# Final LayerNorm and residual add: per-group pipelining across the Vector, GpSimd and Scalar engines

A Trainium2 kernel in raw Bass, reviewed for correctness before it was run.

## The reference

~~~python
import numpy as np
import jax
import jax.numpy as jnp
def _softmax(x, axis=-1):
    return jax.nn.softmax(x, axis=axis)
def _gelu(x):
    return jax.nn.gelu(x, approximate=True)
def _silu(x):
    return jax.nn.silu(x)
def _sigmoid(x):
    return jax.nn.sigmoid(x)
def _layernorm(x, axis=-1, eps=1e-05):
    m = jnp.mean(x, axis=axis, keepdims=True)
    v = jnp.var(x, axis=axis, keepdims=True)
    return (x - m) / jnp.sqrt(v + eps)
def _scatter_add(tgt, idx, src, axis=0):
    return tgt.at[idx].add(src)
def _segment_sum(src, seg, n):
    return jax.ops.segment_sum(src, seg, n)
kernel_name = 'mk_sandwich_d1_jaxref_r8_d91226'
def setup_inputs(seed: int=0):
    np.random.seed(seed)
    _w = jnp.asarray
    def _L0_attn_setup():
        import jax, jax.numpy as jnp
        import numpy as np
        B, S, E = (4, 256, 128)
        H, KVH = (16, 4)
        D = E // H
        QL, KVL = (64, 32)
        ROPE_BASE = 10000.0
        def _rope(x):
            d = x.shape[-1]
            inv_freq = 1.0 / ROPE_BASE ** (jnp.arange(0, d, 2, dtype=jnp.float32) / d)
            t = jnp.arange(x.shape[1], dtype=jnp.float32)
            freqs = jnp.outer(t, inv_freq)
            cos = jnp.cos(freqs)[None, :, None, :].astype(x.dtype)
            sin = jnp.sin(freqs)[None, :, None, :].astype(x.dtype)
            x1, x2 = (x[..., ::2], x[..., 1::2])
            r1 = x1 * cos - x2 * sin
            r2 = x1 * sin + x2 * cos
            return jnp.stack([r1, r2], axis=-1).reshape(x.shape)
        key = jax.random.key(seed)
        ks = jax.random.split(key, 7)
        s = 0.02
        return {'x': jax.random.normal(ks[0], (B, S, E), dtype=jnp.float32), 'Wqa': jax.random.normal(ks[1], (E, QL), dtype=jnp.float32) * s, 'Wqb': jax.random.normal(ks[2], (QL, E), dtype=jnp.float32) * s, 'Wkva': jax.random.normal(ks[3], (E, KVL), dtype=jnp.float32) * s, 'Wkvb': jax.random.normal(ks[4], (KVL, KVH * D * 2), dtype=jnp.float32) * s, 'Wout': jax.random.normal(ks[5], (E, E), dtype=jnp.float32) * s, 'bout': jax.random.normal(ks[6], (E,), dtype=jnp.float32) * s}
    _L0_attn_in = _L0_attn_setup()
    def _L0_ffn_setup():
        import jax, jax.numpy as jnp
        import numpy as np
        DIM = 128
        DEPTH = 2
        HEADS = 8
        DIM_HEAD = 64
        WINDOW = 64
        INNER = HEADS * DIM_HEAD
        HID = int(DIM * 4 * 2 / 3)
        B, N = (2, 1024)
        QK_SCALE = 8.0
        def shift_token(t):
            t1, t2 = jnp.split(t, 2, axis=-1)
            t2 = jnp.pad(t2, ((0, 0), (1, 0), (0, 0)))[:, :-1]
            return jnp.concatenate([t1, t2], axis=-1)
        def l2norm(t):
            return t / jnp.clip(jnp.linalg.norm(t, axis=-1, keepdims=True), 1e-12)
        def rotate_half(x):
            x1, x2 = jnp.split(x, 2, axis=-1)
            return jnp.concatenate([-x2, x1], axis=-1)
        def rotary_xpos(q, k):
            n = q.shape[-2]
            half_idx = jnp.arange(0, DIM_HEAD, 2, dtype=jnp.float32)
            inv_freq = 1.0 / 10000.0 ** (half_idx / DIM_HEAD)
            t = jnp.arange(n, dtype=jnp.float32)
            freqs = t[:, None] * inv_freq[None, :]
            freqs = jnp.concatenate([freqs, freqs], axis=-1)
            base = (half_idx + 0.4 * DIM_HEAD) / (1.4 * DIM_HEAD)
            power = (t - n // 2) / float(WINDOW // 2)
            scale = base[None, :] ** power[:, None]
            scale = jnp.concatenate([scale, scale], axis=-1)
            cos, sin = (jnp.cos(freqs), jnp.sin(freqs))
            q = q * cos * scale + rotate_half(q) * sin * scale
            k = k * cos / scale + rotate_half(k) * sin / scale
            return (q, k)
        def local_attention(q, k, v):
            b, h, n, d = q.shape
            w = n // WINDOW
            bq = q.reshape(b, h, w, WINDOW, d) * QK_SCALE
            bk = k.reshape(b, h, w, WINDOW, d)
            bv = v.reshape(b, h, w, WINDOW, d)
            def look_around(t):
                p = jnp.pad(t, ((0, 0), (0, 0), (1, 0), (0, 0), (0, 0)))
                return jnp.concatenate([p[:, :, :w], p[:, :, 1:]], axis=3)
            bk, bv = (look_around(bk), look_around(bv))
            bt = jnp.arange(n).reshape(w, WINDOW)
            btp = jnp.pad(bt, ((1, 0), (0, 0)), constant_values=-1)
            btk = jnp.concatenate([btp[:w], btp[1:]], axis=1)
            sim = jnp.einsum('bhwid,bhwjd->bhwij', bq, bk)
            i = bt[:, :, None]
            j = btk[:, None, :]
            mask = (i < j) | (i > j + WINDOW) | (j == -1)
            sim = jnp.where(mask, -jnp.finfo(sim.dtype).max, sim)
            attn = jax.nn.softmax(sim, axis=-1)
            out = jnp.einsum('bhwij,bhwjd->bhwid', attn, bv)
            return out.reshape(b, h, n, d)
        def _layer(x, wqkv, qs, ksc, wo, lg, lb, w1, b1, w2, b2):
            b, n, _ = x.shape
            h = shift_token(x)
            qkv = h @ wqkv
            q, k, v = jnp.split(qkv, 3, axis=-1)
            to_heads = lambda t: t.reshape(b, n, HEADS, DIM_HEAD).transpose(0, 2, 1, 3)
            q, k, v = (to_heads(q), to_heads(k), to_heads(v))
            q = l2norm(q) * qs
            k = l2norm(k) * ksc
            q, k = rotary_xpos(q, k)
            o = local_attention(q, k, v)
            o = o.transpose(0, 2, 1, 3).reshape(b, n, INNER)
            x = x + o @ wo
            h = shift_token(x)
            mu = h.mean(-1, keepdims=True)
            var = h.var(-1, keepdims=True)
            h = (h - mu) / jnp.sqrt(var + 1e-05) * lg + lb
            h = h @ w1 + b1
            a, g = jnp.split(h, 2, axis=-1)
            h = a * jax.nn.gelu(g, approximate=False)
            x = x + h @ w2 + b2
            return x
        key = jax.random.key(seed)
        ks = jax.random.split(key, 6)
        return {'x': jax.random.normal(ks[0], (B, N, DIM), jnp.float32), 'wqkv': jax.random.normal(ks[1], (DEPTH, DIM, 3 * INNER), jnp.float32) * 0.02, 'q_scale': jnp.ones((DEPTH, DIM_HEAD), jnp.float32), 'k_scale': jnp.ones((DEPTH, DIM_HEAD), jnp.float32), 'wo': jax.random.normal(ks[2], (DEPTH, INNER, DIM), jnp.float32) * 0.02, 'ln_g': jnp.ones((DEPTH, DIM), jnp.float32), 'ln_b': jnp.zeros((DEPTH, DIM), jnp.float32), 'w1': jax.random.normal(ks[3], (DEPTH, DIM, 2 * HID), jnp.float32) * 0.02, 'b1': jnp.zeros((DEPTH, 2 * HID), jnp.float32), 'w2': jax.random.normal(ks[4], (DEPTH, HID, DIM), jnp.float32) * 0.02, 'b2': jnp.zeros((DEPTH, DIM), jnp.float32)}
    _L0_ffn_in = _L0_ffn_setup()
    _d = {'L0_attn_x': _L0_attn_in['x'], 'L0_attn_Wqa': _L0_attn_in['Wqa'], 'L0_attn_Wqb': _L0_attn_in['Wqb'], 'L0_attn_Wkva': _L0_attn_in['Wkva'], 'L0_attn_Wkvb': _L0_attn_in['Wkvb'], 'L0_attn_Wout': _L0_attn_in['Wout'], 'L0_attn_bout': _L0_attn_in['bout'], 'L0_ffn_wqkv': _L0_ffn_in['wqkv'], 'L0_ffn_q_scale': _L0_ffn_in['q_scale'], 'L0_ffn_k_scale': _L0_ffn_in['k_scale'], 'L0_ffn_wo': _L0_ffn_in['wo'], 'L0_ffn_ln_g': _L0_ffn_in['ln_g'], 'L0_ffn_ln_b': _L0_ffn_in['ln_b'], 'L0_ffn_w1': _L0_ffn_in['w1'], 'L0_ffn_b1': _L0_ffn_in['b1'], 'L0_ffn_w2': _L0_ffn_in['w2'], 'L0_ffn_b2': _L0_ffn_in['b2']}
    _x0 = _d['L0_attn_x']
    _d['L0_attn_x'] = jax.random.normal(jax.random.fold_in(jax.random.key(seed), 1), (8, 256, 128), dtype=_x0.dtype)
    del _x0
    return _d
def reference(L0_attn_x, L0_attn_Wqa, L0_attn_Wqb, L0_attn_Wkva, L0_attn_Wkvb, L0_attn_Wout, L0_attn_bout, L0_ffn_wqkv, L0_ffn_q_scale, L0_ffn_k_scale, L0_ffn_wo, L0_ffn_ln_g, L0_ffn_ln_b, L0_ffn_w1, L0_ffn_b1, L0_ffn_w2, L0_ffn_b2):
    def _L0_attn_ref(x, Wqa, Wqb, Wkva, Wkvb, Wout, bout):
        import jax, jax.numpy as jnp
        import numpy as np
        B, S, E = (4, 256, 128)
        H, KVH = (16, 4)
        D = E // H
        QL, KVL = (64, 32)
        ROPE_BASE = 10000.0
        def _rope(x):
            d = x.shape[-1]
            inv_freq = 1.0 / ROPE_BASE ** (jnp.arange(0, d, 2, dtype=jnp.float32) / d)
            t = jnp.arange(x.shape[1], dtype=jnp.float32)
            freqs = jnp.outer(t, inv_freq)
            cos = jnp.cos(freqs)[None, :, None, :].astype(x.dtype)
            sin = jnp.sin(freqs)[None, :, None, :].astype(x.dtype)
            x1, x2 = (x[..., ::2], x[..., 1::2])
            r1 = x1 * cos - x2 * sin
            r2 = x1 * sin + x2 * cos
            return jnp.stack([r1, r2], axis=-1).reshape(x.shape)
        b, s, _ = x.shape
        scale = D ** (-0.5)
        q = (x @ Wqa @ Wqb).reshape(b, s, H, D)
        kv = (x @ Wkva @ Wkvb).reshape(b, s, KVH, D, 2)
        k, v = (kv[..., 0], kv[..., 1])
        q = _rope(q)
        k = _rope(k)
        g = H // KVH
        k = jnp.repeat(k, g, axis=2)
        v = jnp.repeat(v, g, axis=2)
        scores = jnp.einsum('bqhd,bkhd->bhqk', q, k) * scale
        causal = jnp.triu(jnp.ones((s, s), dtype=bool), k=1)
        scores = jnp.where(causal[None, None], -jnp.inf, scores)
        w = jax.nn.softmax(scores, axis=-1)
        out = jnp.einsum('bhqk,bkhd->bqhd', w, v).reshape(b, s, E)
        return out @ Wout + bout
    def _L0_ffn_ref(x, wqkv, q_scale, k_scale, wo, ln_g, ln_b, w1, b1, w2, b2):
        import jax, jax.numpy as jnp
        import numpy as np
        DIM = 128
        DEPTH = 2
        HEADS = 8
        DIM_HEAD = 64
        WINDOW = 64
        INNER = HEADS * DIM_HEAD
        HID = int(DIM * 4 * 2 / 3)
        B, N = (2, 1024)
        QK_SCALE = 8.0
        def shift_token(t):
            t1, t2 = jnp.split(t, 2, axis=-1)
            t2 = jnp.pad(t2, ((0, 0), (1, 0), (0, 0)))[:, :-1]
            return jnp.concatenate([t1, t2], axis=-1)
        def l2norm(t):
            return t / jnp.clip(jnp.linalg.norm(t, axis=-1, keepdims=True), 1e-12)
        def rotate_half(x):
            x1, x2 = jnp.split(x, 2, axis=-1)
            return jnp.concatenate([-x2, x1], axis=-1)
        def rotary_xpos(q, k):
            n = q.shape[-2]
            half_idx = jnp.arange(0, DIM_HEAD, 2, dtype=jnp.float32)
            inv_freq = 1.0 / 10000.0 ** (half_idx / DIM_HEAD)
            t = jnp.arange(n, dtype=jnp.float32)
            freqs = t[:, None] * inv_freq[None, :]
            freqs = jnp.concatenate([freqs, freqs], axis=-1)
            base = (half_idx + 0.4 * DIM_HEAD) / (1.4 * DIM_HEAD)
            power = (t - n // 2) / float(WINDOW // 2)
            scale = base[None, :] ** power[:, None]
            scale = jnp.concatenate([scale, scale], axis=-1)
            cos, sin = (jnp.cos(freqs), jnp.sin(freqs))
            q = q * cos * scale + rotate_half(q) * sin * scale
            k = k * cos / scale + rotate_half(k) * sin / scale
            return (q, k)
        def local_attention(q, k, v):
            b, h, n, d = q.shape
            w = n // WINDOW
            bq = q.reshape(b, h, w, WINDOW, d) * QK_SCALE
            bk = k.reshape(b, h, w, WINDOW, d)
            bv = v.reshape(b, h, w, WINDOW, d)
            def look_around(t):
                p = jnp.pad(t, ((0, 0), (0, 0), (1, 0), (0, 0), (0, 0)))
                return jnp.concatenate([p[:, :, :w], p[:, :, 1:]], axis=3)
            bk, bv = (look_around(bk), look_around(bv))
            bt = jnp.arange(n).reshape(w, WINDOW)
            btp = jnp.pad(bt, ((1, 0), (0, 0)), constant_values=-1)
            btk = jnp.concatenate([btp[:w], btp[1:]], axis=1)
            sim = jnp.einsum('bhwid,bhwjd->bhwij', bq, bk)
            i = bt[:, :, None]
            j = btk[:, None, :]
            mask = (i < j) | (i > j + WINDOW) | (j == -1)
            sim = jnp.where(mask, -jnp.finfo(sim.dtype).max, sim)
            attn = jax.nn.softmax(sim, axis=-1)
            out = jnp.einsum('bhwij,bhwjd->bhwid', attn, bv)
            return out.reshape(b, h, n, d)
        def _layer(x, wqkv, qs, ksc, wo, lg, lb, w1, b1, w2, b2):
            b, n, _ = x.shape
            h = shift_token(x)
            qkv = h @ wqkv
            q, k, v = jnp.split(qkv, 3, axis=-1)
            to_heads = lambda t: t.reshape(b, n, HEADS, DIM_HEAD).transpose(0, 2, 1, 3)
            q, k, v = (to_heads(q), to_heads(k), to_heads(v))
            q = l2norm(q) * qs
            k = l2norm(k) * ksc
            q, k = rotary_xpos(q, k)
            o = local_attention(q, k, v)
            o = o.transpose(0, 2, 1, 3).reshape(b, n, INNER)
            x = x + o @ wo
            h = shift_token(x)
            mu = h.mean(-1, keepdims=True)
            var = h.var(-1, keepdims=True)
            h = (h - mu) / jnp.sqrt(var + 1e-05) * lg + lb
            h = h @ w1 + b1
            a, g = jnp.split(h, 2, axis=-1)
            h = a * jax.nn.gelu(g, approximate=False)
            x = x + h @ w2 + b2
            return x
        for l in range(DEPTH):
            x = _layer(x, wqkv[l], q_scale[l], k_scale[l], wo[l], ln_g[l], ln_b[l], w1[l], b1[l], w2[l], b2[l])
        return x
    x = L0_attn_x
    x = x + _layernorm(_L0_attn_ref(_layernorm(x, axis=-1), L0_attn_Wqa, L0_attn_Wqb, L0_attn_Wkva, L0_attn_Wkvb, L0_attn_Wout, L0_attn_bout), axis=-1)
    x = x + _layernorm(_L0_ffn_ref(_layernorm(x, axis=-1), L0_ffn_wqkv, L0_ffn_q_scale, L0_ffn_k_scale, L0_ffn_wo, L0_ffn_ln_g, L0_ffn_ln_b, L0_ffn_w1, L0_ffn_b1, L0_ffn_w2, L0_ffn_b2), axis=-1)
    return x
_drawn_inputs = setup_inputs
def setup_inputs(seed=0):
    import zlib
    import numpy as np
    out = dict(_drawn_inputs(seed))
    spreads = {'L0_ffn_q_scale': (1.0, 0.6),
     'L0_ffn_k_scale': (1.0, 0.6),
     'L0_ffn_ln_g': (1.0, 0.6),
     'L0_ffn_ln_b': (0.0, 0.8),
     'L0_ffn_b1': (0.0, 0.8),
     'L0_ffn_b2': (0.0, 0.8)}
    factors = {'L0_attn_Wqa': 64.0, 'L0_attn_Wqb': 64.0, 'L0_ffn_w1': 7.796, 'L0_ffn_w2': 7.542}
    for name, (base, spread) in spreads.items():
        noise = np.random.default_rng([zlib.crc32(name.encode()), seed]).standard_normal(out[name].shape)
        drawn = base * np.exp(spread * noise) if base else spread * noise
        out[name] = jnp.asarray(drawn.astype(out[name].dtype))
    for name, factor in factors.items():
        out[name] = (out[name] * factor).astype(out[name].dtype)
    return out
~~~

## The kernel before

This version passed the check below.

Parts that the change does not touch are left out, as marked.

~~~python
import numpy as np
import concourse.bass as bass
from concourse import mybir
from contextlib import ExitStack
FP32 = mybir.dt.float32
BF16 = mybir.dt.bfloat16
ALU = mybir.AluOpType
ACT = mybir.ActivationFunctionType
AX = mybir.AxisListType
PARTS = 128
BATCH, SEQ, DIM = 8, 256, 128
TILES = SEQ // PARTS
A_HEADS, A_KV = 16, 4
A_D = DIM // A_HEADS
A_GROUP = A_HEADS // A_KV
A_QL, A_KVL = 64, 32
A_QK = A_HEADS + A_KV
A_SCALE = A_D ** -0.5
SPLIT = 3
A_STACK = SPLIT * SPLIT * A_D
A_COLS = PARTS // A_GROUP
DEPTH, HEADS, HD = 2, 8, 64
WINDOW = 64
INNER = HEADS * HD
PAIRS = HEADS // 2
QK_SCALE = 8.0
HID = int(DIM * 4 * 2 / 3)
HCH = [(c, min(PARTS, HID - c)) for c in range(0, HID, PARTS)]
NCH = len(HCH)
GROUPS = BATCH // 2
GT = 2 * TILES
EPS = 1e-5
TINY = 1e-24
NEG = -1e30
C_ID = 0
C_MA = C_ID + PARTS
# ... lines 37 to 39 left out
C_RA = C_MB1 + B1K
C_RB = C_RA + 2 * TILES * A_D
C_END = C_RB + 2 * TILES * 2 * HD
def shape_constants():
    f = np.float32
    c = np.zeros((PARTS, C_END), f)
    q = np.arange(PARTS)[:, None]
    k = np.arange(PARTS)[None, :]
    c[:, C_ID:C_MA] = np.eye(PARTS)
    c[:, C_MA:C_MB0] = np.where(k > q, NEG, 0)
    c[:, C_MB0:C_MB1] = np.where((k > q) | (q > k + WINDOW), NEG, 0)
    q1, k1 = q + PARTS, np.arange(B1K)[None, :] + WINDOW
    c[:, C_MB1:C_RA] = np.where((k1 > q1) | (q1 > k1 + WINDOW), NEG, 0)
    t = np.arange(SEQ, dtype=f)
# ... lines 54 to 61 left out
    inv = f(1.0) / f(10000.0) ** (half / f(HD))
    ang = t[:, None] * inv[None, :]
    cos, sin = np.cos(ang), np.sin(ang)
    base = (half + f(0.4 * HD)) / f(1.4 * HD)
    scale = base[None, :] ** ((t - f(SEQ // 2)) / f(WINDOW // 2))[:, None]
    for n, (lo, hi) in enumerate(((cos, cos), (-sin, sin))):
        tab = np.concatenate([lo, hi], 1)
        both = np.stack([tab * np.tile(scale, 2), tab / np.tile(scale, 2)], 1).astype(f)
# ... lines 70 to 72 left out
ONE = 1
# ... lines 74 to 84 left out
def build_program(nc, a, out):
    ctx = ExitStack()
    with ctx:
        def sb(name, shape, dt=FP32):
            return ctx.enter_context(nc.sbuf_tensor(name, shape, dt))
        def pb(name, shape, dt=FP32):
            return ctx.enter_context(nc.psum_tensor(name, shape, dt))
        def sem(name):
            return ctx.enter_context(nc.semaphore(name))
# ... lines 94 to 102 left out
        mask_b1 = sb("mask_b1", [PARTS, 2, B1K], BF16)
        minus_half = sb("minus_half", [PARTS, 16])
        x_all = sb("x_all", [PARTS, BATCH, TILES, DIM])
        xT = sb("xT", [PARTS, BATCH, SEQ])
# ... lines 107 to 112 left out
        A_W = DIM + 2 * A_KV * A_D
# ... lines 114 to 145 left out
        rs2 = sb("rs2", [PARTS, TILES])
        wqkv = sb("wqkv", [PARTS, 3 * INNER])
        wo = sb("wo", [PARTS, PAIRS, DIM])
        scales = sb("scales", [PARTS, 2, HD])
        tab_c = sb("tab_c", [PARTS, TILES, 2, HD])
        tab_s = sb("tab_s", [PARTS, TILES, 2, HD])
        hT = sb("hT", [PARTS, SEQ])
        sq = sb("sq", [PARTS, TILES, 2, INNER])
        ss = sb("ss", [PARTS, TILES, 2 * HEADS])
        r_qk = sb("r_qk", [PARTS, TILES, 2 * HEADS])
        r_q8 = [sb(f"r_q8{i}", [PARTS, TILES, HEADS]) for i in range(2)]
        rc = sb("rc", [PARTS, TILES, 2, INNER])
        rs = sb("rs", [PARTS, TILES, 2, INNER])
        qkT = [sb(f"qkT{i}", [PARTS, 2, PAIRS, SEQ]) for i in range(2)]
        v_b = [sb(f"v_b{i}", [PARTS, TILES, INNER]) for i in range(2)]
        p_b0 = [sb(f"p_b0{i}", [PARTS, HEADS, PARTS]) for i in range(2)]
        p_b1 = [sb(f"p_b1{i}", [PARTS, HEADS, SEQ]) for i in range(2)]
        mx_b = [sb(f"mx_b{i}", [PARTS, TILES, HEADS]) for i in range(2)]
        nm_b = [sb(f"nm_b{i}", [PARTS, TILES, HEADS]) for i in range(2)]
        sum_b = [sb(f"sum_b{i}", [PARTS, TILES, HEADS]) for i in range(2)]
        inv_b = [sb(f"inv_b{i}", [PARTS, TILES, HEADS]) for i in range(2)]
        pT_b = sb("pT_b", [PARTS, 4, PARTS + SEQ])
        oT_b = sb("oT_b", [PARTS, PAIRS, SEQ])
        w1 = sb("w1", [PARTS, 2 * HID])
        w2 = sb("w2", [PARTS, NCH, DIM])
        b1 = sb("b1", [PARTS, 2, NCH])
        b2 = sb("b2", [PARTS, 1])
        ln_g = sb("ln_g", [PARTS, 1])
        ln_b = sb("ln_b", [PARTS, 1])
        hTf = sb("hTf", [PARTS, 2, SEQ])
        stf = sb("stf", [PARTS, GT, 6])
        mvf = sb("mvf", [PARTS, GT, 2])
        vef = sb("vef", [PARTS, GT])
        rsf = sb("rsf", [PARTS, GT])
        yf = sb("yf", [PARTS, GT, DIM])
        yfT = sb("yfT", [PARTS, GT * PARTS])
        n_heads = NCH * GT * PARTS // SEQ
        gate, act = (pT_k0[:, k * n_heads:(k + 1) * n_heads, :].rearrange("p h q -> p (h q)")
                     .rearrange("p (c n) -> p c n", c=NCH) for k in range(2))
        stl = sb("stl", [PARTS, GROUPS, GT, 6])
        mvl = sb("mvl", [PARTS, GROUPS, GT, 2])
        vel = sb("vel", [PARTS, GROUPS * GT])
        rsl = sb("rsl", [PARTS, GROUPS * GT])
        xl = p_b1[0][:, :, :].rearrange("p h s -> p (h s)").rearrange("p (g t d) -> p g t d", g=GROUPS, t=GT)
        bank = [pb(f"bank{i}", [PARTS, 1024]) for i in range(4)]
        ld_ident, ld_c, ld_x0, ld_x = sem("ld_ident"), sem("ld_c"), sem("ld_x0"), sem("ld_x")
        ld_proj, ld_out = sem("ld_proj"), sem("ld_out")
        ld_att, ld_ffn, ld_m = sem("ld_att"), sem("ld_ffn"), sem("ld_m")
        st_out = sem("st_out")
        names = {}
        def S(name):
            if name not in names:
                names[name] = sem(name)
            return names[name]
        block = ctx.enter_context(nc.Block())
        def plain(eng):
            eng.sem_inc(S("plain"), 1)
        def full(i):
            return bank[i // 2][:, (i % 2) * 512:(i % 2) * 512 + 512]
        USES_Q = [(0, h, 4) for h in range(0, A_HEADS, 4)] + [(1, h, 2) for h in range(0, A_HEADS, 2)]
        NQ = len(USES_Q)
        USES_K = [u for h in range(0, A_HEADS, A_GROUP) for u in ((0, h, 2), (0, h + 2, 2), (1, h, 4))]
        NK = len(USES_K)
        STACKS = [(n, h0, min(8, A_QK - h0)) for h0 in range(0, A_QK, 8) for n in range(TILES)]
        NS = len(STACKS)
        M_LOADS = 16 * SPLIT
        USES_B = [(0, (0, 2, 4, 6)), (0, (1, 3, 5, 7)), (1, (0, 2)), (1, (1, 3)), (1, (4, 6)), (1, (5, 7))]
        NUB = len(USES_B)
        sc_b = [full(2), full(3), full(4)]
        pj = bank[0]
        pt_b = [full(5), full(6)]
        ov_b = full(7)
        def keys_b(qt):
            return PARTS if qt == 0 else B1K
        def p_slice_b(par, qt, h):
            return p_b0[par][:, h, :] if qt == 0 else p_b1[par][:, h, WINDOW:SEQ]
        def done(x, per, first):
            return per * x if first else per * (x - 1)
        lnf = [full(0), full(1)]
        up = [[full(2), full(3)], [full(4), full(5)]]
        down = full(6)
        @block.sync
        def _(e):
            e.dma_start(ident, a["consts"][:, C_ID:C_MA]).then_inc(ld_ident, 16)
# ... lines 230 to 239 left out
            def load_layer(l, first=False):
# ... lines 241 to 248 left out
                if not first:
                    e.wait_ge(S("f_x"), ONE + l * GROUPS)
                    plain(e)
                e.dma_start(w1[:, :], a["L0_ffn_w1"][one, :, :].rearrange("o p n -> p (o n)")).then_inc(ld_ffn, 16)
# ... lines 253 to 270 left out
            with e.Fori(1, DEPTH) as l:
                load_layer(l)
            with e.Fori(0, GROUPS) as g:
                e.wait_ge(S("last_done"), g + 1)
                e.dma_start(out[bass.ds(g * 2, 2), :, :].rearrange("b (t p) d -> p (b t) d", p=PARTS),
                            xl[:, bass.ds(g, 1), :, :].rearrange("p o t d -> p (o t) d")).then_inc(st_out, 16)
            e.wait_ge(st_out, 16 * GROUPS)
        FFN_LOADS = 1 + 3 * NCH + 3
        @block.tensor
        def _(t):
# ... lines 281 to 520 left out
            def b_out(i):
# ... lines 522 to 524 left out
                m.then_inc(S("b_y"), 1)
            def b_step(i, par, one, two, group=None):
                nxt = 1 - par
                last = group is not None
                if one:
                    b_v(i + 1)
# ... lines 531 to 567 left out
            def f_norm_t(i):
                t.wait_ge(S("f_hT"), ONE + i + 1)
                t.wait_ge(S("f_y"), ONE + i)
                for n in range(GT):
                    m = t.transpose(lnf[0][:, n * PARTS:(n + 1) * PARTS], hTf[:, n // TILES, (n % TILES) * PARTS:(n % TILES + 1) * PARTS], ident)
                m.then_inc(S("f_h"), 1)
            def f_back_t(i):
                t.wait_ge(S("f_y"), ONE + i + 1)
                t.wait_ge(S("f_yT"), ONE + i)
                for n in range(GT):
                    m = t.transpose(lnf[1][:, n * PARTS:(n + 1) * PARTS], yf[:, n, :], ident)
                m.then_inc(S("f_ty"), 1)
# ... lines 580 to 612 left out
            with t.Fori(0, DEPTH) as l:
                i0 = l * BATCH
                g0 = l * GROUPS
                t.wait_ge(ld_att, l * 64 + 64)
                t.wait_ge(S("b_masks"), 1)
# ... lines 618 to 637 left out
                plain(t)
                with t.Fori(0, GROUPS - 1) as g:
                    f_body(g0 + g, True)
                f_body(g0 + (GROUPS - 1), False)
            t.wait_ge(S("f_x"), ONE + DEPTH * GROUPS)
            for g in range(GROUPS):
                for n in range(GT):
                    m = t.transpose(full(g)[:, n * PARTS:(n + 1) * PARTS],
                                    xT[:, 2 * g + n // TILES, (n % TILES) * PARTS:(n % TILES + 1) * PARTS], ident)
                m.then_inc(S("last_t"), 1)
        @block.scalar
        def _(s):
# ... lines 650 to 688 left out
            def a_exp(b, u):
# ... lines 690 to 693 left out
                dst = pT_k0[:, h0:h0 + nh, :] if kt == 0 else pT_k1[:, h0:h0 + nh, :]
                s.activation(dst.rearrange("p h q -> p (h q)"), full(2 + u % 2), ACT.Exp, scale=A_SCALE)\
                    .then_inc(S("a_exp"), 1)
            def a_ov(b, k):
# ... lines 698 to 776 left out
            def b_exp(x, par, u, first=False):
# ... lines 778 to 783 left out
                for n, h in enumerate(heads):
                    m = s.activation(p_slice_b(par, qt, h), sc_b[u % 3][:, n * nk:(n + 1) * nk], ACT.Exp,
                                     bias=nm_b[par][:, qt, h:h + 1], scale=r_q8[par][:, qt, h:h + 1],
                                     accum_out=sum_b[par][:, qt, h:h + 1])
                m.then_inc(S("b_exp"), 1)
# ... lines 789 to 820 left out
                    b_exp(i + 1, nxt, 1)
                b_o(i, 1)
                if one:
                    b_exp(i + 1, nxt, 2)
                if two:
                    b_sq(i + 2, 1)
                if one:
                    b_exp(i + 1, nxt, 3)
            def f_gate(i, c):
                h0, n = HCH[c]
                s.wait_ge(S("f_up"), ONE + i * (2 * NCH) + 2 * c + 1)
                s.wait_ge(S("f_act"), ONE + i * NCH)
                s.activation(gate[0:n, c, :], up[0][c % 2][0:n, :], ACT.Gelu, bias=b1[0:n, 1, c:c + 1])\
                    .then_inc(S("f_gate"), 1)
            def f_body(i):
                for c in range(NCH):
                    f_gate(i, c)
            with s.Fori(0, DEPTH) as l:
                i0 = l * BATCH
                s.wait_ge(S("b_zero"), 1)
                s.wait_ge(S("f_x"), ONE + l * GROUPS)
                s.wait_ge(S("a_h0T_out"), ONE + BATCH)
                b_sq(i0, 0, bank[0])
                b_sq(i0, 1, bank[1])
                b_hT(i0 + 1, 1)
                b_v(i0, 0, bank[2], first=True)
                b_sq(i0 + 1, 0, bank[3], back=1)
                b_qkT(i0, 0, 0, first=True)
                b_qkT(i0, 0, 1, first=True)
                b_exp(i0, 0, 0, first=True)
                b_sq(i0 + 1, 1)
                for u in range(1, 4):
                    b_exp(i0, 0, u)
                with s.Fori(0, (BATCH - 2) // 2) as j:
                    b_step(i0 + 2 * j, 2 * j, 0, True, True)
                    b_step(i0 + 2 * j + 1, 2 * j + 1, 1, True, True)
                b_step(i0 + (BATCH - 2), BATCH - 2, 0, True, False)
                b_step(i0 + (BATCH - 1), BATCH - 1, 1, False, False)
                s.wait_ge(ld_ffn, (l + 1) * (16 * FFN_LOADS))
                for g in range(GROUPS):
                    f_body(l * GROUPS + g)
        @block.vector
        def _(v):
            for name in ("a_xn a_rope a_parts a_mx a_mp a_inv a_o a_yin a_ve2 a_h0 b_tab b_ss b_n2 b_rot b_r8 b_scq b_mx b_nm b_inv "
                         "b_p b_pT_dve b_x f_st f_mv f_hT f_ve f_y f_yT f_act f_x").split():
                v.sem_inc(S(name), ONE)
            v.memset(minus_half[:, :], -0.5).then_inc(S("half"), 1)
            own_x = Own(v, S("dve_ax"), 4)
            own_m = Own(v, S("dve_am"), 3)
            own_t = Own(v, S("dve_at"), 7)
            def bcast_heads(x, n, h, d):
                return x.unsqueeze(2).broadcast_to([PARTS, n, h, d])
            def a_stats(k, b0, b1):
                v.wait_ge(ld_x if k else ld_x0, 16)
                for b in range(b0, b1):
                    for n in range(TILES):
                        m = v.bn_stats(st[:, b, n, :], x_all[:, b, n, :])
                m.then_inc(S("a_stat"), 1)
                v.wait_ge(S("a_stat"), 2 * k + 1)
                for b in range(b0, b1):
                    for n in range(TILES):
                        m = v.bn_aggr(mv[:, b, n, :], st[:, b, n, :])
                m.then_inc(S("a_stat"), 1)
                v.wait_ge(S("a_stat"), 2 * k + 2)
                v.tensor_scalar(ve[:, b0:b1, :], mv[:, b0:b1, :, 1], EPS, None, ALU.add).then_inc(S("a_ve"), 1)
            def a_norm(b):
                one = bass.ds(b, 1)
                v.wait_ge(S("a_xnT"), ONE + b)
                for n in range(TILES):
                    m = v.tensor_scalar(xn[:, n, :], x_all[:, one, n, :].rearrange("p o d -> p (o d)"),
                                        mv[:, one, n, 0], rs1[:, one, n], ALU.subtract, ALU.mult)
                m.then_inc(S("a_xn"), 1)
            def a_rope(b, src=full(7)):
                v.wait_ge(S("a_qkv"), ONE + b + 1)
                v.wait_ge(S("a_v"), ONE + b)
                qkv = src[:, 0:TILES * A_W].rearrange("p (t w) -> p t w", t=TILES)
                w = A_QK * A_D
                qk = qkv[:, :, 0:w].rearrange("p t (h d) -> p t h d", d=A_D)
                v.tensor_tensor(rope_c[:, :, :, :], qk, bcast_heads(cos_a, TILES, A_QK, A_D), ALU.mult)
                for k in range(2):
                    v.tensor_tensor(rope_s[:, :, :, k::2], qk[:, :, :, 1 - k::2],
                                    bcast_heads(sin_a[:, :, k::2], TILES, A_QK, A_D // 2), ALU.mult)
                v.tensor_copy(v_new[:, :, :], qkv[:, :, w:A_W]).then_inc(S("a_rope"), 1)
            def a_split(b):
                own_x.begin(b)
                v.wait_ge(S("a_rope"), ONE + b + 1)
                v.wait_ge(S("a_stack"), ONE + b * TILES)
                own_x.step(v.tensor_tensor(rest[:, :, :, :], rope_c[:, :, :, :], rope_s[:, :, :, :], ALU.add))
                for i in range(SPLIT - 1):
                    own_x.step(v.tensor_copy(parts[:, :, :, i, :], rest[:, :, :, :]))
                    last = i == SPLIT - 2
                    m = v.tensor_tensor(parts[:, :, :, i + 1, :] if last else rest[:, :, :, :], rest[:, :, :, :],
                                        parts[:, :, :, i, :], ALU.subtract)
                    if last:
                        m.then_inc(S("a_parts"), 1)
# ... lines 916 to 925 left out
            def a_split_m(b):
                own_m.begin(b)
                v.wait_ge(S("a_mx"), ONE + b * NQ + NQ)
                v.wait_ge(S("a_mT"), ONE + b)
                own_m.step(v.tensor_scalar(m_part[:, :, 0, :], mx_a[:, :, :], -1.0, None, ALU.mult))
                own_m.step(v.scalar_tensor_tensor(out=m_left[:, :, :], in0=mx_a[:, :, :], scalar=-1.0,
                                                  in1=m_part[:, :, 0, :], op0=ALU.mult, op1=ALU.subtract))
                own_m.step(v.tensor_copy(m_part[:, :, 1, :], m_left[:, :, :]))
                v.tensor_tensor(m_part[:, :, 2, :], m_left[:, :, :], m_part[:, :, 1, :], ALU.subtract)\
                    .then_inc(S("a_mp"), 1)
            def a_o(b):
# ... lines 937 to 941 left out
                v.tensor_tensor(o_a[:, :, :].rearrange("p t (h d) -> p t h d", d=A_D), both[:, :, :, 0:A_D],
                                inv_a[:, :, :].unsqueeze(3).broadcast_to([PARTS, TILES, A_HEADS, A_D]), ALU.mult)\
                    .then_inc(S("a_o"), 1)
            def a_stats_of(b, k, src):
# ... lines 946 to 951 left out
                own_t.step(m)
                v.tensor_scalar(ve2[:, :], mv2[:, :, 1], EPS, None, ALU.add).then_inc(S("a_ve2"), 1)
            def a_y(b):
                own_t.begin(b)
                v.wait_ge(S("a_y"), ONE + b + 1)
                v.tensor_tensor(y_a[:, :, :], full(4)[:, 0:TILES * DIM].rearrange("p (t d) -> p t d", t=TILES),
                                bout[:, :].unsqueeze(1).broadcast_to([PARTS, TILES, DIM]), ALU.add)\
                    .then_inc(S("a_yin"), 1)
                v.wait_ge(S("a_yin"), ONE + b + 1)
                a_stats_of(b, 0, y_a)
            def a_x1(b):
                v.wait_ge(S("a_rs2"), ONE + 2 * b + 1)
                v.wait_ge(S("a_h0T"), ONE + b)
                for n in range(TILES):
                    m = v.tensor_scalar(y_a[:, n, :], y_a[:, n, :], mv2[:, n, 0:1], rs2[:, n:n + 1],
                                        ALU.subtract, ALU.mult)
                own_t.step(m)
                x1 = x_all[:, bass.ds(b, 1), :, :].rearrange("p o t d -> p (o t) d")
                own_t.step(v.tensor_tensor(z_a[:, :, :], y_a[:, :, :], x1, ALU.add))
                a_stats_of(b, 1, z_a)
                own_t.step(v.tensor_tensor(x1, y_a[:, :, :], x1, ALU.add))
            def a_h0(b):
                v.wait_ge(S("a_rs2"), ONE + 2 * b + 2)
                for n in range(TILES):
                    m = v.tensor_scalar(z_a[:, n, :], z_a[:, n, :], mv2[:, n, 0:1], rs2[:, n:n + 1],
                                        ALU.subtract, ALU.mult)
                m.then_inc(S("a_h0"), 1)
                own_t.end()
# ... lines 980 to 1046 left out
            def l_tables(l):
                v.wait_ge(ld_att, l * 64 + 64)
                v.wait_ge(S("b_rot"), ONE + l * (BATCH * TILES))
                for n in range(TILES):
                    v.tensor_tensor(tab_c[:, n, :, :], rot_raw[:, 0, n, :, :], scales[:, :, :], ALU.mult)
                    for k in range(2):
                        o = slice(k * (HD // 2), (k + 1) * (HD // 2))
                        p = slice((1 - k) * (HD // 2), (2 - k) * (HD // 2))
                        m = v.tensor_tensor(tab_s[:, n, :, o], rot_raw[:, 1, n, :, o], scales[:, :, p], ALU.mult)
                m.then_inc(S("b_tab"), 1)
                v.wait_ge(S("b_tab"), ONE + l + 1)
            def b_norms(i, n):
                v.wait_ge(S("b_sq"), ONE + 2 * i + n + 1)
                v.wait_ge(S("b_r"), ONE + 2 * i)
                v.tensor_reduce(ss[:, n, :], sq[:, n, :, :].rearrange("p c (h d) -> p (c h) d", d=HD), AX.X, ALU.add)\
                    .then_inc(S("b_ss"), 1)
                v.wait_ge(S("b_ss"), ONE + 2 * i + n + 1)
                v.tensor_scalar(ss[:, n, :], ss[:, n, :], TINY, None, ALU.max).then_inc(S("b_n2"), 1)
            def b_rot(i, n, bank_qk=pj, first=False):
                v.wait_ge(S("b_trT"), ONE + 4 * i - (0 if first else 2 * (TILES - 1 - n)))
                v.wait_ge(S("b_sq"), ONE + 2 * i + n + 1)
                src = bank_qk[:, :].rearrange("p (c h d) -> p c h d", c=2, d=HD)
                v.tensor_tensor(rc[:, n, :, :].rearrange("p c (h d) -> p c h d", d=HD), src,
                                tab_c[:, n, :, :].unsqueeze(2).broadcast_to([PARTS, 2, HEADS, HD]), ALU.mult)
                dst = rs[:, n, :, :].rearrange("p c (h d) -> p c h d", d=HD)
                for k in range(2):
                    o = slice(k * (HD // 2), (k + 1) * (HD // 2))
                    p = slice((1 - k) * (HD // 2), (2 - k) * (HD // 2))
                    m = v.tensor_tensor(dst[:, :, :, o], src[:, :, :, p],
                                        tab_s[:, n, :, o].unsqueeze(2).broadcast_to([PARTS, 2, HEADS, HD // 2]), ALU.mult)
                m.then_inc(S("b_rot"), 1)
            def b_r8(x, par, first=False):
                v.wait_ge(S("b_r"), ONE + 2 * x + 2)
                v.wait_ge(S("b_exp"), ONE + done(x, NUB, first))
                v.tensor_scalar(r_q8[par][:, :, :], r_qk[:, :, 0:HEADS], QK_SCALE, None, ALU.mult)\
                    .then_inc(S("b_r8"), 1)
            def b_max(x, par, u):
# ... lines 1084 to 1091 left out
                v.scalar_tensor_tensor(out=nm_b[par][:, qt, hs], in0=mx_b[par][:, qt, hs], scalar=-1.0,
                                       in1=r_q8[par][:, qt, hs], op0=ALU.mult, op1=ALU.mult).then_inc(S("b_nm"), 1)
            def b_probs(i, par, k):
                v.wait_ge(S("b_exp"), ONE + i * NUB + (4 if k == 0 else 6))
# ... lines 1096 to 1098 left out
                for h in range(h0, h0 + 4):
                    for qt in range(2):
                        m = v.tensor_scalar(p_slice_b(par, qt, h), p_slice_b(par, qt, h),
                                            inv_b[par][:, qt, h:h + 1], None, ALU.mult)
                    m.then_inc(S("b_p"), 1)
            def b_pT_out(i, h):
# ... lines 1105 to 1108 left out
            def b_x(i, b):
                v.wait_ge(S("b_y"), ONE + i + 1)
                x = xT[:, bass.ds(b, 1), :].rearrange("p o s -> p (o s)")
                v.tensor_tensor(x, ov_b[:, 0:SEQ], x, ALU.add).then_inc(S("b_x"), 1)
            def b_step(i, b, par, one, two, group=None):
                nxt = 1 - par
                last = group is not None
                b_max(i, par, 4)
                b_probs(i, par, 0)
# ... lines 1118 to 1153 left out
            def f_stats(i):
                v.wait_ge(S("f_h"), ONE + i + 1)
                for n in range(GT):
                    m = v.bn_stats(stf[:, n, :], lnf[0][:, n * PARTS:(n + 1) * PARTS])
                m.then_inc(S("f_st"), 1)
                v.wait_ge(S("f_st"), ONE + i + 1)
                plain(v)
                for n in range(GT):
                    m = v.bn_aggr(mvf[:, n, :], stf[:, n, :])
                m.then_inc(S("f_mv"), 1)
                v.wait_ge(S("f_mv"), ONE + i + 1)
                v.tensor_scalar(vef[:, :], mvf[:, :, 1], EPS, None, ALU.add).then_inc(S("f_ve"), 1)
            def f_norm(i):
                v.wait_ge(S("f_rs"), ONE + i + 1)
                v.wait_ge(S("f_ty"), ONE + i)
                for n in range(GT):
                    m = v.tensor_scalar(yf[:, n, :], lnf[0][:, n * PARTS:(n + 1) * PARTS], mvf[:, n, 0:1],
                                        rsf[:, n:n + 1], ALU.subtract, ALU.mult)
                m.then_inc(S("f_y"), 1)
            def f_yT(i):
                v.wait_ge(S("f_ty"), ONE + i + 1)
                v.wait_ge(S("f_up"), ONE + i * (2 * NCH))
                v.tensor_scalar(yfT[:, :], lnf[1], ln_g[:, 0:1], ln_b[:, 0:1], ALU.mult, ALU.add).then_inc(S("f_yT"), 1)
            def f_act(i, c):
                h0, n = HCH[c]
# ... lines 1179 to 1181 left out
                v.scalar_tensor_tensor(out=act[0:n, c, :], in0=up[1][c % 2][0:n, :], scalar=b1[0:n, 0, c:c + 1],
                                       in1=gate[0:n, c, :], op0=ALU.add, op1=ALU.mult).then_inc(S("f_act"), 1)
            def f_x(i, g):
                v.wait_ge(S("f_down"), ONE + i + 1)
                x = xT[:, bass.ds(g * 2, 2), :].rearrange("p o s -> p (o s)")
                v.scalar_tensor_tensor(out=x, in0=down[:, :], scalar=b2[:, 0:1], in1=x, op0=ALU.add, op1=ALU.add)\
                    .then_inc(S("f_x"), 1)
            def f_body(i, g, more):
# ... lines 1190 to 1192 left out
                if more:
                    f_stats(i + 1)
                f_act(i, 1)
                if more:
                    f_norm(i + 1)
                f_act(i, 2)
                if more:
                    f_yT(i + 1)
                f_x(i, g)
            with v.Fori(0, DEPTH) as l:
                i0 = l * BATCH
                g0 = l * GROUPS
                v.wait_ge(S("a_h0T_out"), ONE + BATCH)
                v.wait_ge(S("f_x"), ONE + g0)
                v.wait_ge(S("b_vp"), ONE + TILES * i0)
                plain(v)
                v.tensor_copy(hT[0:64, :], xT[0:64, 0, :]).then_inc(S("b_hT"), 1)
                v.tensor_copy(hT[64:128, 1:SEQ], xT[64:128, 0, 0:SEQ - 1]).then_inc(S("b_hT"), 1)
                l_tables(l)
                for n in range(TILES):
                    b_rot(i0, n, bank[n], first=True)
                    b_norms(i0, n)
                    v.wait_ge(S("b_rot"), ONE + 2 * i0 + n + 1)
                    v.tensor_tensor(rc[:, n, :, :], rc[:, n, :, :], rs[:, n, :, :], ALU.add).then_inc(S("b_add"), 1)
                b_r8(i0, 0, first=True)
                b_rot(i0 + 1, 0, bank[3])
                b_norms(i0 + 1, 0)
                for u in range(3):
                    b_max(i0, 0, u)
                b_rot(i0 + 1, 1)
                b_norms(i0 + 1, 1)
                b_max(i0, 0, 3)
                with v.Fori(0, (BATCH - 2) // 2) as j:
                    b_step(i0 + 2 * j, 2 * j, 0, True, True)
                    b_step(i0 + 2 * j + 1, 2 * j + 1, 1, True, True)
                b_step(i0 + (BATCH - 2), BATCH - 2, 0, True, False)
                v.wait_ge(ld_ffn, (l + 1) * (16 * FFN_LOADS))
                b_step(i0 + (BATCH - 1), BATCH - 1, 1, False, False, g0)
                with v.Fori(0, GROUPS - 1) as g:
                    f_body(g0 + g, g, True)
                f_body(g0 + (GROUPS - 1), GROUPS - 1, False)
            for g in range(GROUPS):
                v.wait_ge(S("last_t"), g + 1)
                for n in range(GT):
                    m = v.bn_stats(stl[:, g, n, :], full(g)[:, n * PARTS:(n + 1) * PARTS])
            m.then_inc(S("last_st"), 1)
            v.wait_ge(S("last_st"), 1)
            for g in range(GROUPS):
                for n in range(GT):
                    m = v.bn_aggr(mvl[:, g, n, :], stl[:, g, n, :])
            m.then_inc(S("last_mv"), 1)
            v.wait_ge(S("last_mv"), 1)
            v.tensor_scalar(vel[:, :], mvl[:, :, :, 1].rearrange("p g t -> p (g t)"), EPS, None, ALU.add)\
                .then_inc(S("last_ve"), 1)
            v.wait_ge(S("last_rs"), 1)
            for g in range(GROUPS):
                for n in range(GT):
                    m = v.tensor_scalar(xl[:, g, n, :], full(g)[:, n * PARTS:(n + 1) * PARTS], mvl[:, g, n, 0:1],
                                        rsl[:, g * GT + n:g * GT + n + 1], ALU.subtract, ALU.mult)
                m.then_inc(S("last_n"), 1)
                v.wait_ge(S("last_n"), g + 1)
                v.tensor_tensor(xl[:, g, :, :], xl[:, g, :, :],
                                x_all[:, 2 * g:2 * g + 2, :, :].rearrange("p b t d -> p (b t) d"), ALU.add)\
                    .then_inc(S("last_done"), 1)
        @block.gpsimd
        def _(g):
            for name in ("a_v a_rs2 b_r b_add b_qkr f_rs").split():
                g.sem_inc(S(name), ONE)
            g.wait_ge(S("half"), 1)
            def a_rs(k, b0, b1):
                g.wait_ge(S("a_ve"), k + 1)
                w = (b1 - b0) * TILES
                g.tensor_tensor(rs1[:, b0:b1, :].rearrange("p b t -> p (b t)"),
                                ve[:, b0:b1, :].rearrange("p b t -> p (b t)"), minus_half[:, 0:w], ALU.pow)\
                    .then_inc(S("a_rs"), 1)
            def a_v(b, par, first=False):
                g.wait_ge(S("a_rope"), ONE + b + 1)
                if not first:
                    g.wait_ge(S("a_pv"), ONE + (b - 1) * A_KV)
                plain(g)
                g.tensor_copy(v_a[par][:, :, :, 0:A_D], v_new[:, :, :].rearrange("p t (h d) -> p t h d", d=A_D))\
                    .then_inc(S("a_v"), 1)
            def a_rs2(b):
                for k in range(2):
                    g.wait_ge(S("a_ve2"), ONE + 2 * b + k + 1)
                    g.tensor_tensor(rs2[:, :], ve2[:, :], minus_half[:, 0:TILES], ALU.pow).then_inc(S("a_rs2"), 1)
            def a_step(b, par, prev, one):
                if one:
                    a_v(b + 1, 1 - par)
                if prev:
                    a_rs2(b - 1)
            a_rs(0, 0, 2)
            a_v(0, 0, first=True)
            a_rs(1, 2, BATCH)
            a_step(0, 0, False, True)
            with g.Fori(0, (BATCH - 2) // 2) as j:
                a_step(2 * j + 1, 1, True, True)
                a_step(2 * j + 2, 0, True, True)
            a_step(BATCH - 1, 1, True, False)
            a_rs2(BATCH - 1)
            def b_norm(i, n, first=False):
                if not first:
                    g.wait_ge(S("b_rot"), ONE + 2 * i + n + 1)
                    g.tensor_tensor(rc[:, n, :, :], rc[:, n, :, :], rs[:, n, :, :], ALU.add).then_inc(S("b_add"), 1)
                g.wait_ge(S("b_n2"), ONE + 2 * i + n + 1)
                g.wait_ge(S("b_r8"), ONE + i)
                g.tensor_tensor(r_qk[:, n, :], ss[:, n, :], minus_half[:, :], ALU.pow).then_inc(S("b_r"), 1)
                g.wait_ge(S("b_r"), ONE + 2 * i + n + 1)
                g.wait_ge(S("b_add"), ONE + 2 * i + n + 1)
                k = rc[:, n, 1, :].rearrange("p (h d) -> p h d", d=HD)
                g.tensor_tensor(k, k, r_qk[:, n, HEADS:2 * HEADS].unsqueeze(2).broadcast_to([PARTS, HEADS, HD]),
                                ALU.mult).then_inc(S("b_qkr"), 1)
            def f_rs(i):
                g.wait_ge(S("f_ve"), ONE + i + 1)
                g.tensor_tensor(rsf[:, :], vef[:, :], minus_half[:, 0:GT], ALU.pow).then_inc(S("f_rs"), 1)
            with g.Fori(0, DEPTH) as l:
                for n in range(TILES):
                    b_norm(l * BATCH, n, first=True)
                with g.Fori(1, BATCH) as b:
                    for n in range(TILES):
                        b_norm(l * BATCH + b, n)
                with g.Fori(0, GROUPS) as q:
                    f_rs(l * GROUPS + q)
            g.wait_ge(S("last_ve"), 1)
            g.tensor_tensor(rsl[:, :], vel[:, :], minus_half[:, :], ALU.pow).then_inc(S("last_rs"), 1)
_INS = ["L0_attn_x", "L0_attn_Wqa", "L0_attn_Wqb", "L0_attn_Wkva", "L0_attn_Wkvb", "L0_attn_Wout", "L0_attn_bout",
        "L0_ffn_wqkv", "L0_ffn_q_scale", "L0_ffn_k_scale", "L0_ffn_wo", "L0_ffn_ln_g", "L0_ffn_ln_b", "L0_ffn_w1",
        "L0_ffn_b1", "L0_ffn_w2", "L0_ffn_b2"]
def kernel(**inputs):
    import numpy as _np
    import concourse.bacc as _bacc
    from concourse import mybir as _mybir
    from concourse.bass_utils import run_bass_kernel_spmd as _run
    nc = _bacc.Bacc("TRN2", target_bir_lowering=False, num_devices=1)
    arrays, args = {}, {}
    for name in _INS:
        x = _np.ascontiguousarray(inputs[name])
        arrays[f"in_{name}_dram"] = x
        args[name] = nc.dram_tensor(f"in_{name}_dram", x.shape, _mybir.dt.from_np(x.dtype), kind="ExternalInput").ap()
    arrays["consts_dram"] = shape_constants()
    args["consts"] = nc.dram_tensor("consts_dram", arrays["consts_dram"].shape, _mybir.dt.float32,
                                    kind="ExternalInput").ap()
    out = nc.dram_tensor("out_dram", (BATCH, SEQ, DIM), _mybir.dt.float32, kind="ExternalOutput").ap()
    build_program(nc, args, out)
    r = _run(nc, [arrays], core_ids=[0])
    return r.results[0]["out_dram"]
~~~

## The change

The closing LayerNorm used to run as whole-batch phases: all statistics on the Vector engine, one reciprocal square root on GpSimd, then normalise and add on Vector. This version runs it group by group. Vector computes the statistics of group g, GpSimd raises the variance to -1/2, Vector forms the shift -mean·rs, and Scalar applies `Identity(scale·x + bias)` straight from PSUM into `xl`. Vector then adds the residual, so the normalisation overlaps later groups' statistics and each store can start earlier.

~~~diff
--- before.py
+++ after.py
@@ -183,10 +183,11 @@
         gate, act = (pT_k0[:, k * n_heads:(k + 1) * n_heads, :].rearrange("p h q -> p (h q)")
                      .rearrange("p (c n) -> p c n", c=NCH) for k in range(2))
         stl = sb("stl", [PARTS, GROUPS, GT, 6])
         mvl = sb("mvl", [PARTS, GROUPS, GT, 2])
-        vel = sb("vel", [PARTS, GROUPS * GT])
-        rsl = sb("rsl", [PARTS, GROUPS * GT])
+        vel = sb("vel", [PARTS, GROUPS, GT])
+        rsl = sb("rsl", [PARTS, GROUPS, GT])
+        shl = sb("shl", [PARTS, GROUPS, GT])
         xl = p_b1[0][:, :, :].rearrange("p h s -> p (h s)").rearrange("p (g t d) -> p g t d", g=GROUPS, t=GT)
         bank = [pb(f"bank{i}", [PARTS, 1024]) for i in range(4)]
         ld_ident, ld_c, ld_x0, ld_x = sem("ld_ident"), sem("ld_c"), sem("ld_x0"), sem("ld_x")
         ld_proj, ld_out = sem("ld_proj"), sem("ld_out")
@@ -858,8 +859,14 @@
                 b_step(i0 + (BATCH - 1), BATCH - 1, 1, False, False)
                 s.wait_ge(ld_ffn, (l + 1) * (16 * FFN_LOADS))
                 for g in range(GROUPS):
                     f_body(l * GROUPS + g)
+            for g in range(GROUPS):
+                s.wait_ge(S("last_sh"), g + 1)
+                for n in range(GT):
+                    m = s.activation(xl[:, g, n, :], full(g)[:, n * PARTS:(n + 1) * PARTS], ACT.Identity,
+                                     bias=shl[:, g, n:n + 1], scale=rsl[:, g, n:n + 1])
+                m.then_inc(S("last_n"), 1)
         @block.vector
         def _(v):
             for name in ("a_xn a_rope a_parts a_mx a_mp a_inv a_o a_yin a_ve2 a_h0 b_tab b_ss b_n2 b_rot b_r8 b_scq b_mx b_nm b_inv "
                          "b_p b_pT_dve b_x f_st f_mv f_hT f_ve f_y f_yT f_act f_x").split():
@@ -1230,31 +1237,36 @@
                 b_step(i0 + (BATCH - 1), BATCH - 1, 1, False, False, g0)
                 with v.Fori(0, GROUPS - 1) as g:
                     f_body(g0 + g, g, True)
                 f_body(g0 + (GROUPS - 1), GROUPS - 1, False)
-            for g in range(GROUPS):
+            def last_stats(g):
                 v.wait_ge(S("last_t"), g + 1)
                 for n in range(GT):
                     m = v.bn_stats(stl[:, g, n, :], full(g)[:, n * PARTS:(n + 1) * PARTS])
-            m.then_inc(S("last_st"), 1)
-            v.wait_ge(S("last_st"), 1)
-            for g in range(GROUPS):
+                m.then_inc(S("last_st"), 1)
+                v.wait_ge(S("last_st"), g + 1)
                 for n in range(GT):
                     m = v.bn_aggr(mvl[:, g, n, :], stl[:, g, n, :])
-            m.then_inc(S("last_mv"), 1)
-            v.wait_ge(S("last_mv"), 1)
-            v.tensor_scalar(vel[:, :], mvl[:, :, :, 1].rearrange("p g t -> p (g t)"), EPS, None, ALU.add)\
-                .then_inc(S("last_ve"), 1)
-            v.wait_ge(S("last_rs"), 1)
-            for g in range(GROUPS):
-                for n in range(GT):
-                    m = v.tensor_scalar(xl[:, g, n, :], full(g)[:, n * PARTS:(n + 1) * PARTS], mvl[:, g, n, 0:1],
-                                        rsl[:, g * GT + n:g * GT + n + 1], ALU.subtract, ALU.mult)
-                m.then_inc(S("last_n"), 1)
+                m.then_inc(S("last_mv"), 1)
+                v.wait_ge(S("last_mv"), g + 1)
+                v.tensor_scalar(vel[:, g, :], mvl[:, g, :, 1], EPS, None, ALU.add).then_inc(S("last_ve"), 1)
+            def last_shift(g):
+                v.wait_ge(S("last_rs"), g + 1)
+                v.scalar_tensor_tensor(out=shl[:, g, :], in0=mvl[:, g, :, 0], scalar=-1.0, in1=rsl[:, g, :],
+                                       op0=ALU.mult, op1=ALU.mult).then_inc(S("last_sh"), 1)
+            def last_sum(g):
                 v.wait_ge(S("last_n"), g + 1)
                 v.tensor_tensor(xl[:, g, :, :], xl[:, g, :, :],
                                 x_all[:, 2 * g:2 * g + 2, :, :].rearrange("p b t d -> p (b t) d"), ALU.add)\
                     .then_inc(S("last_done"), 1)
+            last_stats(0)
+            for g in range(1, GROUPS):
+                last_stats(g)
+                last_shift(g - 1)
+            last_sum(0)
+            last_shift(GROUPS - 1)
+            for g in range(1, GROUPS):
+                last_sum(g)
         @block.gpsimd
         def _(g):
             for name in ("a_v a_rs2 b_r b_add b_qkr f_rs").split():
                 g.sem_inc(S(name), ONE)
@@ -1312,10 +1324,11 @@
                     for n in range(TILES):
                         b_norm(l * BATCH + b, n)
                 with g.Fori(0, GROUPS) as q:
                     f_rs(l * GROUPS + q)
-            g.wait_ge(S("last_ve"), 1)
-            g.tensor_tensor(rsl[:, :], vel[:, :], minus_half[:, :], ALU.pow).then_inc(S("last_rs"), 1)
+            for q in range(GROUPS):
+                g.wait_ge(S("last_ve"), q + 1)
+                g.tensor_tensor(rsl[:, q, :], vel[:, q, :], minus_half[:, 0:GT], ALU.pow).then_inc(S("last_rs"), 1)
 _INS = ["L0_attn_x", "L0_attn_Wqa", "L0_attn_Wqb", "L0_attn_Wkva", "L0_attn_Wkvb", "L0_attn_Wout", "L0_attn_bout",
         "L0_ffn_wqkv", "L0_ffn_q_scale", "L0_ffn_k_scale", "L0_ffn_wo", "L0_ffn_ln_g", "L0_ffn_ln_b", "L0_ffn_w1",
         "L0_ffn_b1", "L0_ffn_w2", "L0_ffn_b2"]
 def kernel(**inputs):
~~~

## The check

The check is the build for the chip, then a run in the instruction-level simulator with its race detector on. The run must end, and the outputs must be finite and agree with the reference within bounds. The ways it can end:

A. it passes
B. a data race: two accesses to the same memory (SBUF, PSUM or DRAM) that nothing orders, a PSUM bank conflict among them
C. a semaphore race: a wait that different increments can meet, or an increment or clear that is not ordered with a wait and can change what the wait sees
D. deadlock or hang: instructions wait on each other for ever, whether the build finds the cycle, the simulator stops, or the run times out
E. NaN or inf turns up in an output or on the way
F. wrong values: finite, but they differ from the reference by more than the check allows
G. a read of memory that was never written or still holds another tile's data, or an access out of bounds
H. the build refuses the kernel: no space, an operand or instruction that the hardware rules do not allow, or a check of the builder such as low-precision accumulation
I. the chip stops the program with an error

## The review, before the run

**Semaphore counts, with GROUPS = 4.**
- `last_t`: Tensor increments four times without waiting on anything in this tail. Vector waits for g+1.
- `last_st`, `last_mv`, `last_ve`: one Vector increment per `last_stats(g)`, now inside the function. The waits are g+1 on Vector and q+1 on GpSimd.
- `last_rs`: four GpSimd increments; `last_shift(g)` waits for g+1.
- `last_sh`: four Vector increments; Scalar waits for g+1.
- `last_n`: four Scalar increments, and Vector no longer increments it. `last_sum(g)` waits for g+1.
- `last_done`: four increments against sync's g+1.

Each semaphore has one incrementing engine, starts at zero and carries no `ONE` offset on either side. No wait can be met by a foreign increment.

**Deadlock.** Vector's order is stats 0, stats 1, shift 0, stats 2, shift 1, stats 3, shift 2, sum 0, shift 3, sums 1 to 3.
- Shift 0 needs `last_rs` ≥ 1, which needs only `last_ve` ≥ 1 from stats 0.
- Sum 0 needs `last_n` ≥ 1, which needs only shift 0.
- Shift 3 needs `last_rs` ≥ 4, which needs stats 3, already issued.
- Sum 3 needs Scalar's fourth group, which needs shift 3, issued before it.

There is no cycle.

**`xl`, which aliases `p_b1[0]`.** This deserves the least trust, because its first writer moved from Vector to Scalar. Earlier users are Vector's memset of the first `WINDOW` columns, Scalar's `b_exp`, Vector's `b_probs` and Tensor's transposes of the probabilities. Scalar's first write follows `last_sh` ≥ 1. That follows Vector's wait on `last_t`, whose increment is on a Tensor transpose later than every attention read. The memset and `b_probs` come earlier in Vector's own stream. All old accesses are therefore ordered before the new write. Afterwards `last_sum` reads and rewrites `xl[:, g]` behind `last_n`, and the store waits on `last_done`. Scalar's write of group g+1 is disjoint from Vector's sum of group g. The size fits: 4·4·128 = 2048 = 8·256.

**PSUM.** `full(0)` to `full(3)` are four separate 2 KiB banks. Scalar reads `full(g)` only after `last_sh`. Before that, Vector has waited on `last_st` for its own reads of that bank, and on `last_t` for Tensor's writes. Meanwhile Vector may read, and Tensor may write, only later banks. Per the Trainium skill's PSUM page, different banks may be used at once. Nothing writes these banks after the final transposes.

**Small tiles.**
- `stl` and `mvl`: the same-engine read-after-write is guarded by `last_st` and `last_mv`, both with constant values.
- `shl` reads `mvl[:, g, :, 0]` behind `last_mv` and `rsl[:, g, :]` behind `last_rs`.
- Scalar reads `rsl` without waiting on `last_rs` itself. The order is transitive: GpSimd, `last_rs`, `last_shift`, `last_sh`, Scalar.
- `vel` and `rsl` groups occupy separate 16-byte slices, never reused.

**Shapes and operands.** `vel[:, g, :]`, `mvl[:, g, :, 1]`, `rsl[:, q, :]` and `minus_half[:, 0:GT]` are all [128, 4]. The bias and scale `[:, g, n:n+1]` are [128, 1] pointers, the form `b_exp` already uses. GpSimd touches only SBUF. The GpSimd loop uses `q`, so the engine name `g` is not overwritten. `m` is local in `last_stats`.

**Activation table.** The skill's ScalarE page lists identity among the cheap functions found in every set, so it is available whichever set is active.

**Space.** `shl` adds 64 bytes per partition. The aliasing of `xl`, `gate` and `act` hints at a tight SBUF. The shown tiles do not suggest a margin that small, but part of the allocation is hidden.

**Numerics.** `(x - mean)·rs` becomes `x·rs + (-mean·rs)`. This costs accuracy only when the mean greatly exceeds the deviation, which is not expected across 128 features here. EPS still goes in before the power, so no infinity arises. All four groups of `shl`, `rsl` and `xl` are written before they are read.

Chances: A 94%, B 2%, C 0.5%, D 0.5%, E 0.3%, F 1%, G 0.2%, H 1.3%, I 0.2%.

Forecast: A

## The result

The version passed the check.

## Which parts matter

Each of these was run through the same check:

- the change without its part at lines 862 to 862 (from `@block.vector`) of the kernel before: deadlocked ("DeadlockException: Deadlock detected! / simulate(): machine quiescent with 10 timeline(s) still parked — deadlock: /   core 0 I-5193: parked on SemWait { wait: SyncWait { sync_type: semaphore, id: 209, ant_name: Some("last_n"), wait_mode: sem_ge_imm, wait_value: Some(1), wait_reg: None }, receive_overhead_ns: 7 }")
- the change without its part at lines 1316 to 1317 (from `g.wait_ge(S("last_ve"), 1)`) of the kernel before: read memory that it had not written, or went out of bounds ("RuntimeError: Attempt to read data for sbuf tensor vel (id: 102) accessed memory that's partially uninitialized")

## Why

The change splits one batch-wide chain into four group chains that cross three engines. Every hand-over therefore needs a count that moves with the group.

**Vector to GpSimd.** `last_stats(g)` ends with `v.tensor_scalar(vel[:, g, :], mvl[:, g, :, 1], EPS, None, ALU.add).then_inc(S("last_ve"), 1)`. GpSimd waits with `g.wait_ge(S("last_ve"), q + 1)` and reads only `vel[:, q, :]`. One run put the old GpSimd lines back: `g.wait_ge(S("last_ve"), 1)`, then one operation over all of `vel`. The first group's increment meets that wait, when only 4 of the 16 columns are certain to be written. The run stopped with "accessed memory that's partially uninitialized" on `vel`. Count and slice have to move together. With the old lines `last_rs` would also end at 1 while `last_shift(1)` waits for 2; the run ended before that could show.

**Vector to Scalar and back.** In Vector's code order, shifts 0, 1 and 2 come before `last_sum(0)`, and `last_shift(GROUPS - 1)` comes before sums 1 to 3. Each shift raises `last_sh`. Scalar waits for g + 1, writes `xl[:, g]` and raises `last_n`, which `last_sum(g)` awaits. Every shift thus stands before the sum that needs it. A run without the Scalar block left `last_n` with no incrementer: the message names a timeline parked on `last_n` with value 1, the wait of `last_sum(0)`. Placing `last_sum(0)` ahead of `last_shift(0)` would have parked Vector on Scalar and Scalar on Vector (not run).

**Scalar's other operand.** Scalar reads `rsl` with no wait on `last_rs`. The order is indirect: `last_shift(g)` waits for `last_rs` at g + 1 before it raises `last_sh`. A Scalar wait on `last_rs` in place of `last_sh` would have ordered `rsl` but left `shl` possibly unwritten (not run).

**PSUM banks.** The final transposes follow `t.wait_ge(S("f_x"), ONE + DEPTH * GROUPS)`, so they come after the last layer's updates of `xT`. `full(0)` to `full(3)` are four banks, one per group. Scalar opens `full(g)` only after `last_sh`, and before that Vector has waited on `last_st` at g + 1 for its own reads. An unchanged `v.wait_ge(S("last_st"), 1)` inside the function would be met at once from the second group on, and `bn_aggr` could read `stl` early (not run).

**`xl`.** It lies over `p_b1[0]`, used in attention by Scalar, Vector and Tensor. Its first write in the tail is now Scalar's, behind `last_sh`. That signal follows Vector's earlier work and, through `last_t`, Tensor's. Groups of `xl` are disjoint, and the store waits on `last_done`.

**Values.** `scale=rsl`, `bias=shl` with `shl = -mean * rs` gives `x * rs - mean * rs`, the old `(x - mean) * rs` with other rounding.

The pass shows that the check found no fault in the whole order. The two left-out runs show only that the Scalar block is the sole source of `last_n`, and that the GpSimd loop must match the per-group `vel`. No run isolates the Vector call order, the `xl` reuse or the numeric margin, and whether the change saves time is not shown.

## On a chip

The Trainium skill's PSUM page says that two engines on the same bank and quadrant at once raise an error on the chip; in this tail the code keeps Vector, Scalar and Tensor on different banks or orders them by `last_t`, `last_st` and `last_sh`, so none is expected. Whether the Scalar normalisation rounds on the chip as it does in the simulator, and whether the pipeline is faster, is shown by nothing here.

## The review in hindsight

The forecast was right. The deciding step was writing out Vector's order, "stats 0, stats 1, shift 0, stats 2, shift 1, stats 3, shift 2, sum 0, shift 3, sums 1 to 3", and checking each wait against an increment already issued. Counting `last_n` as Scalar's alone agrees with the run that deadlocked on it. Tying `last_ve` to q+1 agrees with the run that read unwritten `vel`.

One gap: the review says that Tensor increments `last_t` "without waiting on anything in this tail", which is true of the tail's own signals but leaves an earlier one unnamed. Directly before that loop stands `t.wait_ge(S("f_x"), ONE + DEPTH * GROUPS)`. That wait places the transposes after the last layer's updates of `xT`, and it belonged in the PSUM paragraph. Leaving it out did not change the verdict: it is met by Vector's last `f_x`, before Vector enters the tail, so it adds no cycle.

## What to carry to other kernels

When a whole-batch phase is split into groups, move the wait value and the slice read behind it together on every engine; a wait left at 1 is met by the first group while the rest of the tile may still be unwritten. When work moves to another engine, find the new incrementer of each semaphore the old code raised; if there is none, a consumer that still waits on it parks for ever. Then write each engine's instruction order in one column and check that every wait's producer does not stand behind that wait.
